# A change to a kernel

A Trainium2 kernel in raw Bass. Each change is traced through the code before it is run; then its result is given, and at the end why.

## The inputs

From the reference program:

~~~python
kernel_name = 'mk_gps_d1_gnn_r16_6ddc1e'
~~~

The reference program's inputs, by name, type and shape:

~~~text
x: float32 [6250, 256]
src: int32 [100000]
dst: int32 [100000]
L0_gnn_W1: float32 [256, 256]
L0_gnn_b1: float32 [256]
L0_gnn_W2: float32 [256, 256]
L0_gnn_att_src: float32 [256]
L0_gnn_att_dst: float32 [256]
L0_gnn_b2: float32 [256]
L0_mix_w_qkv: float32 [1536, 256]
L0_mix_w_out: float32 [256, 512]
L0_mix_b_out: float32 [256]
L0_ffn_Wg: float32 [256, 8]
L0_ffn_bg: float32 [8]
L0_ffn_W1: float32 [8, 256, 512]
L0_ffn_b1: float32 [8, 512]
L0_ffn_W2: float32 [8, 512, 256]
L0_ffn_b2: float32 [8, 256]
~~~

## The kernel

This version passes the check below. Parts that the changes do not touch are left out, as marked.

~~~python
import concourse.bass as bass
from concourse import mybir
from contextlib import ExitStack
F32 = mybir.dt.float32
BF16 = mybir.dt.bfloat16
I32 = mybir.dt.int32
ALU = mybir.AluOpType
ACT = mybir.ActivationFunctionType
AX = mybir.AxisListType
P = 128
N, D, E = 6250, 256, 100000
NB = 50
# ... lines 13 to 15 left out
TG = 7
TP = TG * P
NT = 784
GV = 8
NV = 832
NG = NV // GV
W = D + 2
HEADS, DH = 8, 64
INNER = HEADS * DH
NE, HID = 8, 512
# ... lines 26 to 32 left out
TB = 5
TT = TB * P
class Steps:
    def __init__(self, eng, sem, pace):
        self.eng, self.sem, self.pace, self.n, self.base = eng, sem, pace, 0, 0
    def add(self, ins):
        ins.then_inc(self.sem, 1)
        self.n += 1
    def last(self, plain=False):
        if self.n or not isinstance(self.base, int):
            hold(self.eng, self.sem, self.base + self.n, self.pace, plain)
    def loop(self, done, per):
        self.outer = (self.base, self.n, per)
        self.base, self.n = self.base + self.n + done * per, 0
    def end(self, bodies):
        base, n, per = self.outer
        assert self.n == per, (self.n, per)
        self.base, self.n = base, n + bodies * per
def hold(eng, sem, value, pace, plain=False):
    eng.wait_ge(sem, value)
    if not isinstance(value, int) and not plain:
        eng.sem_inc(pace, 1)
def layernorm(v, st, src, pitch, X, stats, sm, mean, rstd, act_root, root_done, apply=True):
# ... lines 56 to 81 left out
    with v.Fori(0, NB // TB) as i:
        for k in range(TB):
            ins = v.tensor_scalar(X[:, bass.ds(i * (TB * XP) + k * XP, D)],
                                  src[:, bass.ds(i * (TB * pitch) + k * pitch, D)], mean[:, bass.ds(i * TB + k, 1)], rstd[:, bass.ds(i * TB + k, 1)],
                                  ALU.subtract, ALU.mult)
        st.loop(i, 1)
        st.add(ins)
    st.end(NB // TB)
# ... lines 90 to 92 left out
def program(nc, x, src, dst, gW1, gb1, gW2, att_s, att_d, gb2, w_qkv, w_out, b_out, Wg, bg, fW1, fb1, fW2, fb2, out):
    ctx = ExitStack()
    def dram(name, shape, dt=F32):
        return nc.dram_tensor(name, shape, dt, kind="Internal").ap()
# ... lines 97 to 104 stand in the diff
    wm_rows = dram("wm_rows", (TP, 2 * P))
    ad_edge = dram("ad_edge", (TP * P + NP, 1))
    XS = dram("XS", (NTL * P, W))
    YS = dram("YS", ((2 * NP + NTL * P), D))
    with ctx:
# ... lines 110 to 117 left out
            def sem(name):
                sems.append(nc.alloc_semaphore(name=name))
                return sems[-1]
            return sem
        sb, pb, sem = mk(ctx)
        X = sb("X", [P, NB * XP])
        ACC = sb("ACC", [P, NB * W])
        ident = sb("ident", [P, P])
        iota_f = sb("iota_f", [P, P])
# ... lines 127 to 131 left out
        pace = {n: sem("pace_" + n) for n in ("act", "pe", "dve", "pool", "sp")}
        Xb = X[:, :].rearrange("p (b d) -> p b d", d=XP)
        Ab = ACC[:, :].rearrange("p (b d) -> p b d", d=W)
        edges = ctx.enter_context(ExitStack())
        sb, pb, sem = mk(edges)
        idx = sb("idx", [P, TP], I32)
        rel = sb("rel", [P, TP])
        blkv = sb("blkv", [1, TP], I32)
        tvI = sb("tvI", [P, TG], I32)
        blkS = sb("blkS", [P, TP], BF16)
        start = sb("start", [P, NB], I32)
        io_b = sb("io_b", [P, NB], BF16)
        with ExitStack() as sc:
            sb, pb, _ = mk(sc)
# ... lines 146 to 150 left out
            sT = sb("sT", [P, TG, P], I32)
            dT = sb("dT", [P, TG, P], I32)
            dF = sb("dF", [P, TG, P])
            sF = sb("sF", [P, TG, P])
            sE = sb("sE", [P, TP], I32)
# ... lines 156 to 167 stand in the diff
            tv = sb("tv", [P, TG])
# ... lines 169 to 197 stand in the diff
            e_in = sem("a_e_in")
            written = sem("a_written")
            tiles_out = sem("a_tiles_out")
            rows_in = sem("a_rows_in")
            ends_ready = sem("a_ends_ready")
            tv_ready = sem("a_tv_ready")
            bv_out = sem("a_bv_out")
            gathered = sem("a_gathered")
# ... lines 206 to 213 stand in the diff
            steps = sem("a_steps")
            low_ready = sem("a_low_ready")
            block = sc.enter_context(nc.Block())
            parts = NB // TB // 2
            def table_rows(eng, scale, i, first, sems):
                for k in range(TB):
                    ins = scale(ACC[:, bass.ds(i * (TB * W) + (first + k) * W, D)],
                                X[:, bass.ds(i * (TB * XP) + (first + k) * XP, D)],
                                dinv[:, bass.ds(i * TB + first + k, 1)])
                ins.then_inc(sems, 1)
            @block.gpsimd
            def _(g):
                g.memset(ident[:, :], 0.0).then_inc(consts, 1)
                g.iota(iota_f[:, :], [[1, P]], base=0, channel_multiplier=0,
# ... lines 228 to 250 stand in the diff
                for a, to in ((src, sT), (dst, dT)):
                    whole = (TG - 1) * P * P
                    left = (E - whole) // P
                    sp.dma_start(to[:, 0:TG - 1, :], a[0:whole].rearrange("(g t p) -> t g p", p=P, t=P)).then_inc(e_in, 16)
# ... lines 255 to 269 stand in the diff
                sp.dma_start(low_s.rearrange("(g t p) -> t g p", t=P, p=P), lowsB[:, :, :]).then_inc(written, 16)
                sp.wait_ge(a_blank, 1)
                sp.dma_start(ad_edge.rearrange("(p f) o -> p (f o)", p=P), blank[:, :]).then_inc(written, 16)
                sp.wait_ge(tv_ready, 2)
                sp.dma_start(blk_row.rearrange("(g t) -> t g", t=P), bvI[:, :], allow_slow_non_contiguous=True).then_inc(bv_out, 16)
                sp.wait_ge(bv_out, 80)
                sp.dma_start(blkv[:, :], blk_row.unsqueeze(0)).then_inc(bv_out, 16)
                for k in range(parts):
                    for j in range(2):
                        sp.wait_ge(y_ready[j], k + 1)
                        b = (j * parts + k) * TB
                        sp.dma_start(node_rows(table1)[:, b:b + TB, :], Ab[:, b:b + TB, 0:D]).then_inc(written, 16)
# ... lines 282 to 284 left out
            def _(a):
                body = slice(0, FULL * P)
# ... lines 287 to 293 left out
                with a.Fori(0, NB // TB) as i:
                    for k in range(TB):
                        rows_x = X[:, bass.ds(i * (TB * XP) + k * XP, D)]
                        ins = a.activation(rows_x, rows_x, ACT.Identity, bias=shift[:, bass.ds(i * TB + k, 1)],
                                           scale=rstd[:, bass.ds(i * TB + k, 1)])
                    ins.then_inc(normed, 1)
                a.wait_ge(root_in, 2)
                a.activation(sm[:, 1, :], sm[:, 0, :], ACT.Sqrt).then_inc(root_out, 1)
                a.wait_ge(normed, NB // TB)
                a.wait_ge(dinv_ready, 1)
                with a.Fori(0, parts) as i:
# ... lines 305 to 334 stand in the diff
                v.memset(Xb[:, FULL:NB, :], 0.0).then_inc(padded, 1)
# ... lines 336 to 348 stand in the diff
                st.last()
                v.tensor_copy(endF[:, 0:2, :], endI[:, :, :]).then_inc(ends_ready, 1)
                st.add(v.tensor_scalar(lowI[:, :, :], sT[:, :, :], P - 1, None, ALU.bitwise_and))
                st.last()
# ... lines 353 to 371 stand in the diff
                st.last()
                v.wait_ge(x_in, 32)
                layernorm(v, st, X, XP, X, stats, sm, mean[:, :], rstd[:, :], root_in, root_out, apply=False)
# ... lines 375 to 381 stand in the diff
                st.last()
                st.add(v.memset(dq[:, :], 0.0))
                st.last()
                st.add(v.tensor_tensor_scan(vs[:, :], tmp[:, :], dq[:, :], 0.0, ALU.add, ALU.add))
                st.last()
                st.add(v.tensor_tensor(vs[:, :], vs[:, :], tmp[:, :], ALU.subtract))
                st.last()
                st.add(v.tensor_tensor(tmp[:, :], rows[:, 0, :], vs[:, :], ALU.subtract))
                st.last()
                st.add(v.tensor_copy(dq[:, 0:1], tmp[:, 0:1]))
                st.add(v.tensor_tensor(dq[:, 1:TP], tmp[:, 1:TP], tmp[:, 0:TP - 1], ALU.subtract))
                st.last()
                for k in range(TG):
                    s = viota[:, k:k + 1]
                    st.add(v.tensor_scalar(tmp[:, :], vs[:, :], s, None, ALU.is_le, ALU.add,
                                           accum_out=tv[:, k:k + 1]))
                    st.add(v.scalar_tensor_tensor(rows[:, 0, :], vs[:, :], s, dq[:, :], ALU.is_le, ALU.mult,
                                                  accum_out=bv[:, k:k + 1]))
# ... lines 400 to 403 left out
                v.tensor_copy(tvI[:, :], tv[:, :]).then_inc(tv_ready, 1)
                st.add(v.tensor_scalar(tmp[:, 0:TG], bv[:, :], float(NB - 1), None, ALU.min))
                st.last()
# ... lines 407 to 455 stand in the diff
                st.last()
                st.last()
                v.sem_inc(dinv_ready, 1)
                v.wait_ge(normed, NB // TB)
                with v.Fori(0, parts) as i:
                    table_rows(v, lambda to, rows_x, d: v.tensor_scalar(to, rows_x, d, None, ALU.mult), i,
                               parts * TB, y_ready[1])
                st.last()
        def skewed(eng, stages, n=NB):
            lag = len(stages) - 1
            first = lag + lag % 2 + 2
            for step in range(first):
                for j, f in enumerate(stages):
                    if step >= j:
                        f(step - j, (step - j) % 2)
            with eng.Fori(first // 2, n // 2) as i:
                for h in range(2):
                    for j, f in enumerate(stages):
# ... lines 474 to 483 left out
        class Slots:
            def __init__(self, sc, tag, slots, table):
                sb, pb, sem = mk(sc)
# ... lines 487 to 504 left out
        def aggregate(slots, weighted, side=None):
# ... lines 506 to 509 left out
            def rounds(eng, body, name):
                before, make, after = side[name] if side else (None, lambda eng: [], None)
# ... lines 512 to 537 left out
            with ExitStack() as sc:
                sb, pb, sem = mk(sc)
# ... lines 540 to 552 left out
                def _(a):
                    a.wait_ge(extra, 1)
                    def fill(s, at):
                        if weighted:
                            a.copy(G[:, s, :, D + 1], ME[:, at])
                        a.copy(ring[:, s, :], idx[:, at]).then_inc(idx_ready, 1)
# ... lines 559 to 599 left out
                def _(v):
                    v.memset(G[:, :, :, D:W], 1.0).then_inc(extra, 1)
                    v.sem_inc(added, banks)
                    def onehots(s, at):
                        for k in range(GV):
                            if weighted:
                                ins = v.tensor_scalar(S[:, s % 2, k, :], iota_f[:, :], rel[:, at(k)], WE[:, at(k)],
                                                      ALU.is_equal, ALU.mult)
                            else:
                                ins = v.tensor_scalar(S[:, s % 2, k, :], iota_f[:, :], rel[:, at(k)], None,
                                                      ALU.is_equal)
                        ins.then_inc(onehot, 1)
                    onehots(0, lambda k: slice(k, k + 1))
                    regs = [v.alloc_register(name=f"{tag}block{k}") for k in range(GV)]
                    def body(g, step):
                        for s in range(SLOTS):
                            onehots(s + 1, lambda k: bass.ds(g * (SLOTS * GV) + (s + 1) * GV + k, 1))
                            v.load(regs, blkv[0:1, bass.ds(g * (SLOTS * GV) + s * GV, GV)])
                            for k in range(GV):
# ... lines 619 to 622 left out
                                v.tensor_tensor(o, o, ps[k % banks][:, 0:W], ALU.add).then_inc(added, 1)
# ... lines 624 to 626 left out
        def linear_attention(sc):
            sb, pb, sem = mk(sc)
# ... lines 629 to 657 left out
            turned = sem("m_turned")
# ... lines 659 to 687 left out
            def pe(t):
                def turn(n, par):
# ... lines 690 to 694 left out
                    ins.then_inc(turned, 1)
# ... lines 696 to 746 left out
            def dve_before(v):
                st = Steps(v, steps, pace["dve"])
                for n, (_, _, _, to, c, f) in enumerate(turns):
                    v.wait_ge(wt, n + 1)
                    v.tensor_copy(to[:, c, f * P:(f + 1) * P], pk[:, (n % 2) * 512:(n % 2) * 512 + P]).then_inc(wc, 1)
# ... lines 752 to 799 left out
        sb, pb, sem = mk(edges)
# ... lines 801 to 803 left out
        with ExitStack() as sc:
            sb, pb, sem = mk(sc)
# ... lines 806 to 809 left out
            junk = sb("junk", [P, D])
# ... lines 811 to 820 left out
            turned = sem("c_turned")
# ... lines 822 to 831 left out
            def _(sp):
                sp.dma_start(W1[:, :, :], gW1.rearrange("(k p) n -> p k n", p=P)).then_inc(w_in, 16)
                sp.dma_start(W2[:, :, 0:D], gW2.rearrange("(k p) n -> p k n", p=P)).then_inc(w_in, 16)
                sp.dma_start(att[:, 0, :], att_s.partition_broadcast(P)).then_inc(w_in, 16)
                sp.dma_start(att[:, 1, :], att_d.partition_broadcast(P)).then_inc(w_in, 16)
# ... lines 837 to 841 left out
                sp.dma_start(node_rows(table2), Ab[:, :, 0:D]).then_inc(saved, 16)
# ... lines 843 to 845 left out
            def _(g):
                g.memset(blank[:, :], 0.0).then_inc(blanked, 1)
                g.wait_ge(blanked, 1)
                g.memset(blank[:, D:D + 1], float(1 << 20)).then_inc(blanked, 1)
            @block.vector
            def _(v):
                v.wait_ge(w_in, 80)
                for j in range(2):
                    for k in range(2):
                        if j + k:
                            v.wait_ge(w_ready, 2 * j + k)
                        v.scalar_tensor_tensor(junk[:, :], W2[:, k, 0:D], 1.0, att[:, j, :], ALU.mult, ALU.mult,
                                               accum_out=W2[:, k, D + j:D + j + 1]).then_inc(w_ready, 1)
# ... lines 859 to 884 left out
            def _(t):
                t.wait_ge(w_ready, 4)
                def turn(n, par):
# ... lines 888 to 891 left out
                    ins.then_inc(turned, 1)
# ... lines 893 to 900 left out
                def xw(n, par):
                    hold(t, h_ready, n + 1, pace["pe"])
                    reuse(t, xw_out, n, pace["pe"])
                    for k in range(2):
                        ins = t.matmul(px[par][:, 0:W], HT[:, par, k, :], W2[:, k, :], start=(k == 0), stop=(k == 1))
                    ins.then_inc(xw_done, 1)
                skewed(t, [rest_step, turn, hidden, xw])
        with ExitStack() as sc:
            sb, pb, sem = mk(sc)
            def spare(k, n=1, dt=F32):
                return ACC[:, k * TP:(k + n) * TP]
            parts = sb("d_parts", [P, 3, NB], BF16)
            rest = sb("d_rest", [P, NB])
            LR = sb("d_LR", [P, 2, GV * P], BF16)
# ... lines 915 to 921 stand in the diff
            R = spare(11)[:, 0:2 * GV * NB].rearrange("p (h k b) -> p h k b", h=2, k=GV)
            row = ACC[0:1, 12 * TP:12 * TP + 5 * P].rearrange("p (k q) -> p k q", q=P)
            rw = ACC[0:1, 13 * TP - 2 * P:13 * TP + 8 * P].rearrange("p (k q) -> p k q", q=P)
            ZM = spare(9, 2).rearrange("p (j e) -> p j e", j=2)
            WV = spare(0, 2).rearrange("p (g e) -> p g e", e=2 * P)
            Z, M = ZM[:, 0, :], ZM[:, 1, :]
            pr = [pb(f"d_pr{i}", [P, 512]) for i in range(2)]
            pt = [pb(f"d_pt{i}", [P, 512]) for i in range(2)]
            pe = pb("d_pe", [P, 512])
            consts = sem("d_consts")
# ... lines 932 to 937 left out
            turned = sem("d_turned")
            copied = [sem("d_copied_act"), sem("d_copied_dve")]
            d_in = sem("d_d_in")
# ... lines 941 to 949 left out
            cleared = sem("d_cleared")
            steps = sem("d_steps")
            block = sc.enter_context(nc.Block())
# ... lines 953 to 959 stand in the diff
                    sp.dma_start(LR[:, h, :], low_s[bass.ds(i * (2 * GV * P) + h * (GV * P), GV * P)
                                                    ].partition_broadcast(P)).then_inc(low_in[h], 16)
                load(0, 0)
                load(0, 1)
                with sp.Fori(1, half // 2) as i:
# ... lines 965 to 974 left out
            def _(g):
                g.iota(pidx[:, :], [[0, 1]], base=0, channel_multiplier=1,
                       allow_small_or_imprecise_dtypes=True).then_inc(consts, 1)
# ... lines 978 to 986 left out
                g.memset(ACC[:, 2 * TP:9 * TP], 0.0).then_inc(cleared, 1)
                g.memset(ACC[:, 11 * TP:], 0.0).then_inc(cleared, 1)
                g.wait_ge(cleared, 2)
            @block.scalar
            def _(a):
                later.first_indices(a)
                for n in range(0, TG, 2):
                    a.wait_ge(turned, n + 1)
                    a.copy(Z[:, n * P:(n + 1) * P], pt[0][:, 0:P]).then_inc(copied[0], 1)
                a.wait_ge(e_ready, 2)
                a.activation(Z, Z, ACT.Exp).then_inc(w_ready, 1)
                for n in range(0, 2 * TG, 2):
                    a.wait_ge(turned, TG + n + 1)
                    a.copy(WE[:, (n // 2) * P:(n // 2 + 1) * P], pt[0][:, 0:P]).then_inc(copied[0], 1)
            @block.tensor
            def _(t):
# ... lines 1003 to 1022 left out
                for n in range(TG):
                    if n >= 2:
                        t.wait_ge(copied[n % 2], n // 2)
                    t.transpose(pt[n % 2][:, 0:P], vals[:, n::TG], ident[:, :]).then_inc(turned, 1)
                t.wait_ge(ends_ready, 2)
                for k in range(3):
                    ins = t.transpose(pe[0:1, k * P:(k + 1) * P], ends[:, 2 + k:3 + k], ident[:, :])
                ins.then_inc(ends_turned, 1)
                t.wait_ge(carry_ready, 1)
                for k in range(3):
                    ins = t.transpose(pe[:, 384 + k:385 + k], rw[:, k, :], ident[0:1, 0:1])
                ins.then_inc(ends_turned, 1)
                t.wait_ge(gathered, 16 * TG)
                t.wait_ge(copied[0], (TG + 1) // 2)
                t.wait_ge(copied[1], TG // 2)
                for n in range(2 * TG):
                    if n >= 2:
                        t.wait_ge(copied[n % 2], ((TG + 1) // 2, TG // 2)[n % 2] + n // 2)
                    t.transpose(pt[n % 2][:, 0:P], WV[:, n // 2, (n % 2) * P:(n % 2 + 1) * P],
                                ident[:, :]).then_inc(turned, 1)
            @block.vector
            def _(v):
# ... lines 1045 to 1051 stand in the diff
                st.last()
                st.add(v.tensor_copy(ends[:, 0:1], dF[:, 0:1]))
                st.add(v.tensor_copy(ends[:, 1:2], dF[:, TP - 1:TP]))
                st.add(v.tensor_tensor(rest[:, :], AS[:, :], parts[:, 0, :], ALU.subtract))
                st.add(v.tensor_tensor(same[:, 1:TP], dF[:, 1:TP], dF[:, 0:TP - 1], ALU.is_equal))
# ... lines 1057 to 1061 left out
                st.add(v.tensor_tensor(rest[:, :], rest[:, :], parts[:, 1, :], ALU.subtract))
# ... lines 1063 to 1066 left out
                v.wait_ge(consts, 1)
                def spread(i, h):
# ... lines 1069 to 1072 left out
                    v.tensor_tensor(OB[:, h, :, :],
                                    blkS[:, bass.ds(i * (2 * GV) + h * GV, GV)].unsqueeze(2).to_broadcast([P, GV, NB]),
                                    io_b[:, :].unsqueeze(1).to_broadcast([P, GV, NB]),
                                    ALU.is_equal).then_inc(lt_ready, 1)
                def pick(i, h):
                    hold(v, r_done, i * 2 + h + 1, pace["dve"])
                    hold(v, lt_ready, i * 2 + h + 1, pace["dve"])
                    v.tensor_tensor(R[:, h, :, :], pr[h][:, 0:GV * NB].rearrange("p (k b) -> p k b", b=NB),
                                    OB[:, h, :, :], ALU.mult).then_inc(picked, 1)
# ... lines 1082 to 1093 left out
                first, last = row[:, 0, :], row[:, 1, :]
# ... lines 1095 to 1116 left out
                for n in range(1, TG, 2):
                    v.wait_ge(turned, n + 1)
                    v.tensor_copy(Z[:, n * P:(n + 1) * P], pt[1][:, 0:P]).then_inc(copied[1], 1)
                v.wait_ge(copied[0], (TG + 1) // 2)
                v.wait_ge(copied[1], TG // 2)
# ... lines 1122 to 1163 left out
                v.tensor_tensor(Z, Z, M, ALU.subtract).then_inc(e_ready, 1)
                v.wait_ge(wm_out, 32)
                v.memset(ACC[:, 9 * TP:11 * TP], 0.0)
                for n in range(1, 2 * TG, 2):
                    v.wait_ge(turned, TG + n + 1)
                    v.tensor_copy(ME[:, (n // 2) * P:(n // 2 + 1) * P], pt[1][:, 0:P]).then_inc(copied[1], 1)
                v.wait_ge(turned, 3 * TG)
# ... lines 1171 to 1173 left out
        sb, pb, sem = mk(ctx)
        wgt = sb("wgt", [P, 2, NB])
        mean, rstd = dinv, AS
        with ExitStack() as sc:
            sb, pb, sem = mk(sc)
# ... lines 1179 to 1194 left out
            rows_in = [sem("f_rows_in0"), sem("f_rows_in1")]
            taken = sem("f_taken")
            turned = sem("f_turned")
# ... lines 1198 to 1208 left out
            def _(sp):
                sp.dma_start(brow[:, 0, :], gb2.partition_broadcast(P)).then_inc(w_in, 16)
                sp.dma_start(brow[:, 1, :], b_out.partition_broadcast(P)).then_inc(w_in, 16)
                def load(n, par):
                    if not isinstance(n, int) or n >= 2:
                        hold(sp, summed, n - 1, pace["sp"])
                    for rows, to in ((table2, XW), (x_pad, XR)):
                        sp.dma_start(to[:, par, :, :], rows[bass.ds(n * (2 * P), 2 * P), :].rearrange(
                            "(b l) c -> l b c", l=P)).then_inc(rows_in[par], 16)
# ... lines 1218 to 1246 left out
            def _(t):
                def turn(n, par):
# ... lines 1249 to 1254 left out
                    ins.then_inc(turned, 1)
                def mix(n, par):
                    hold(t, xt_ready, n + 1, pace["pe"])
                    reuse(t, summed, n, pace["pe"])
                    for b in range(2):
                        to = pm[par][:, b * D:(b + 1) * D]
# ... lines 1261 to 1324 left out
        sb, pb, sem = mk(g_all)
# ... lines 1326 to 1329 left out
        with ExitStack() as sc:
            sb, pb, sem = mk(sc)
# ... lines 1332 to 1340 left out
            tri = sb("g_tri", [P, NE, NE])
# ... lines 1342 to 1356 left out
            consts = sem("g_consts")
            taken = sem("g_taken")
            turned = sem("g_turned")
# ... lines 1360 to 1369 left out
            def _(sp):
                sp.dma_start(GW[:, :, :], Wg.rearrange("(k p) e -> p k e", p=P)).then_inc(w_in, 16)
                sp.dma_start(GB[:, :], bg.unsqueeze(0)).then_inc(w_in, 16)
# ... lines 1373 to 1379 left out
            def _(g):
                g.memset(tri[:, :, :], 1.0).then_inc(consts, 1)
                g.memset(ones[:, :], 1.0).then_inc(consts, 1)
                g.memset(upper[:, :], 1.0).then_inc(consts, 1)
                g.iota(token[:, :], [[P, NB]], base=0, channel_multiplier=1,
                       allow_small_or_imprecise_dtypes=True).then_inc(consts, 1)
                g.wait_ge(consts, 4)
                g.affine_select(out=tri[:, :, :], in_=tri[:, :, :], compare_op=ALU.is_gt, fill=0.0,
                                base=0, pattern=[[-1, NE], [1, NE]], channel_multiplier=0).then_inc(consts, 1)
                g.affine_select(out=upper[:, :], in_=upper[:, :], compare_op=ALU.is_gt, fill=0.0,
                                base=0, pattern=[[1, P]], channel_multiplier=-1).then_inc(consts, 1)
# ... lines 1391 to 1410 left out
            def _(t):
                t.wait_ge(w_in, 32)
                t.wait_ge(consts, 6)
                def turn(n, par):
# ... lines 1415 to 1420 left out
                    ins.then_inc(turned, 1)
                def gate(n, par):
                    hold(t, xt_ready, n + 1, pace["pe"])
                    reuse(t, sc_ready, n, pace["pe"])
                    for b in range(2):
                        to = pg[par][:, b * NE:(b + 1) * NE]
# ... lines 1427 to 1436 left out
            def _(v):
# ... lines 1438 to 1451 left out
                v.wait_ge(consts, 6)
# ... lines 1453 to 1522 left out
        with ExitStack() as sc:
            sb, pb, sem = mk(sc)
# ... lines 1525 to 1534 left out
            to = sb("h_to", [P, 2], I32)
# ... lines 1536 to 1541 left out
            consts = sem("h_consts")
            rows_in = [sem("h_rows_in0"), sem("h_rows_in1")]
            turned = sem("h_turned")
# ... lines 1545 to 1560 left out
            def _(sp):
                sp.dma_start(B1[:, :], fb1.rearrange("e h -> (e h)").partition_broadcast(P)).then_inc(b_in, 16)
                sp.dma_start(B2[:, :], fb2.rearrange("e h -> (e h)").partition_broadcast(P)).then_inc(b_in, 16)
                def load(n, par):
                    reuse(sp, turned, n, pace["sp"])
                    reuse(sp, to_ready, n, pace["sp"])
                    sp.dma_start(XR[:, par, :], XS[bass.ds(n * P, P), :]).then_inc(rows_in[par], 16)
                skewed(sp, [load], NTL)
            @block.gpsimd
            def _(g):
                g.iota(place[:, :], [[0, 1]], base=0, channel_multiplier=1,
                       allow_small_or_imprecise_dtypes=True).then_inc(consts, 1)
# ... lines 1573 to 1591 left out
            def _(t):
                reg1 = t.alloc_register(name="expert_up")
                reg2 = t.alloc_register(name="expert_down")
                def turn(n, par):
# ... lines 1596 to 1599 left out
                    ins.then_inc(turned, 1)
# ... lines 1601 to 1626 left out
            def _(v):
                reg1 = v.alloc_register(name="expert_b1")
                reg2 = v.alloc_register(name="expert_b2")
                v.wait_ge(consts, 1)
                v.wait_ge(b_in, 32)
                def target(n, par):
                    hold(v, rows_in[par], n * 8 + (16 if par == 0 else 8), pace["dve"])
                    if isinstance(n, int):
                        v.memset(own[:, 3:4], float(n * P)).then_inc(ids, 1)
                    else:
                        v.tensor_scalar(own[:, 3:4], own[:, 3:4], float(P), None, ALU.add).then_inc(ids, 1)
# ... lines 1638 to 1640 left out
                    v.tensor_tensor(own[:, 1:2], own[:, 0:1], XR[:, par, D + 1:D + 2], ALU.not_equal).then_inc(ids, 1)
# ... lines 1642 to 1665 left out
                def bias_y(n, par):
# ... lines 1667 to 1672 left out
                    v.tensor_copy(to[:, par:par + 1], later[:, 2, par:par + 1]).then_inc(kept3, 1)
# ... lines 1674 to 1676 left out
        with ExitStack() as sc:
            sb, pb, sem = mk(sc)
# ... lines 1679 to 1695 left out
            def _(a):
# ... lines 1697 to 1705 left out
                a.dma_start(out[last * P:FULL * P, :].rearrange("(b l) d -> l b d", l=P),
                            Ab[:, last:FULL, 0:D]).then_inc(stored, 16)
                a.dma_start(out[FULL * P:N, :], Ab[0:REST, FULL, 0:D]).then_inc(stored, 16)
# ... lines 1709 to 1711 left out
                def add(n, par):
                    acc = ACC[:, bass.ds(n * (TB * W), TB * W)].rearrange("p (b c) -> p b c", c=W)[:, :, 0:D]
                    hold(v, y_in[par], n * 16 + (32 if par == 0 else 16), pace["dve"])
                    v.tensor_tensor(acc, acc, YB[:, par, 0, :].rearrange("p (b d) -> p b d", d=D), ALU.add
                                    ).then_inc(half, 1)
                    hold(v, half, n + 1, pace["dve"])
                    v.tensor_tensor(acc, acc, YB[:, par, 1, :].rearrange("p (b d) -> p b d", d=D), ALU.add
                                    ).then_inc(added, 1)
# ... lines 1720 to 1737 left out
~~~

## The check

Each version is built for the chip and then run in the instruction-level simulator with its race detector on. The run must end, and the outputs must be finite and agree with the reference within bounds. A version can fail by a data race, a semaphore race, a deadlock, NaN or inf, wrong values, a read of memory that it has not written, or a refusal by the build. The simulator fills memory that was never written with NaN and refuses most reads of bytes that still belong to an earlier tile.

## Change 1, to the kernel above

~~~diff
--- before.py
+++ after.py
@@ -97,8 +97,8 @@
     x_pad = dram("x_pad", (NP, D))
     table1 = dram("table1", (NP, D))
     table2 = dram("table2", (NP, D))
-    src_rows = dram("src_rows", (TP, P), I32)
-    dst_rows = dram("dst_rows", (TP, P), I32)
+    src_rows = dram("src_rows", (TP, P))
+    dst_rows = dram("dst_rows", (TP, P))
     ends = dram("ends", (4, TP))
     blk_row = dram("blk_row", (TP,), I32)
     low_s = dram("low_s", (TP * P,), BF16)
@@ -156,12 +156,12 @@
             lowI = sb("lowI", [P, TG, P], I32)
             lowsB = sb("lowsB", [P, TG, P], BF16)
             blank = sb("blank", [P, TP + NB])
-            tri = sb("tri", [P, 2, P])
+            shifts = sb("shifts", [P, 2, P])
             deg = sb("deg", [P, NB])
             pre = sb("pre", [P, 4, NB])
             endI = sb("endI", [P, 2, TG], I32)
             endF = sb("endF", [P, 4, TG])
-            rows = sb("rows", [P, 2, TP])
+            rows = sb("rows", [P, 3, TP])
             vs = sb("vs", [P, TP])
             dq = sb("dq", [P, TP])
             tmp = sb("tmp", [P, TP])
@@ -169,29 +169,27 @@
             bv = sb("bv", [P, TG])
             bvI = sb("bvI", [P, TG], I32)
             viota = sb("viota", [P, TG])
-            srcV = sb("srcV", [P, TG, P], I32)
-            dstV = sb("dstV", [P, TG, P], I32)
             srcVf = sb("srcVf", [P, TG, P])
             dstVf = sb("dstVf", [P, TG, P])
-            dE = sb("dE", [P, TP], I32)
-            blkD = sb("blkD", [P, TP], BF16)
-            lowE = sb("lowE", [P, TP], BF16)
-            blkEi = sb("blkEi", [P, TP], I32)
-            io_l = sb("io_l", [P, P], BF16)
-            OL = sb("OL", [P, 2, GV, P], BF16)
-            OB = sb("OB", [P, 2, GV, NB], BF16)
-            zero = sb("zero", [P, P], BF16)
+            node = sb("node", [P, NB])
+            tiles = sb("tiles", [P, NB])
+            tilesI = sb("tilesI", [P, NB], I32)
+            before = sb("before", [P, NB])
+            first = sb("first", [P, NB + 1])
+            junk = sb("junk_a", [P, P])
+            ahead = ACC[:, 0:NB * P].rearrange("p (b e) -> p b e", e=P)
             tp = [pb(f"tpA{i}", [P, 512]) for i in range(2)]
-            hist = pb("hist", [P, 512])
-            psum = pb("pre_psum", [P, 512])
-            deg_ready = sem("a_deg_ready")
+            nxt = pb("a_nxt", [P, 512])
+            tiles_ready = sem("a_tiles_ready")
+            ahead_in = sem("a_ahead_in")
+            first_ready = sem("a_first_ready")
             shift = sb("shift", [P, NB])
             pad_out = sem("a_pad_out")
             norm_ready = sem("a_norm_ready")
             normed = sem("a_normed")
             dinv_ready = sem("a_dinv_ready")
             a_blank = sem("a_blank")
-            prefixed = sem("a_prefixed")
+            next_done = sem("a_next_done")
             consts = sem("a_consts")
             padded = sem("a_padded")
             x_in = sem("a_x_in")
@@ -206,8 +204,6 @@
             vf_ready = sem("a_vf_ready")
             turned = sem("a_turned")
             copied = sem("a_copied")
-            oh_ready = sem("a_oh_ready")
-            oh_used = sem("a_oh_used")
             root_in = sem("a_root_in")
             root_out = sem("a_root_out")
             y_ready = [sem("a_y_ready_act"), sem("a_y_ready_dve")]
@@ -228,23 +224,32 @@
                        allow_small_or_imprecise_dtypes=True).then_inc(consts, 1)
                 g.iota(viota[:, :], [[P, TG]], base=0, channel_multiplier=1,
                        allow_small_or_imprecise_dtypes=True).then_inc(consts, 1)
-                g.memset(zero[:, :], 0.0).then_inc(consts, 1)
-                g.memset(tri[:, :, :], 1.0).then_inc(consts, 1)
+                g.memset(shifts[:, :, :], 0.0).then_inc(consts, 1)
+                g.iota(node[:, :], [[P, NB]], base=0, channel_multiplier=1,
+                       allow_small_or_imprecise_dtypes=True).then_inc(consts, 1)
                 g.iota(pre[:, 3, :], [[P, NB]], base=TP * P, channel_multiplier=1,
                        allow_small_or_imprecise_dtypes=True).then_inc(consts, 1)
                 g.memset(blank[:, :], 0.0).then_inc(a_blank, 1)
                 g.wait_ge(consts, 6)
-                g.affine_select(out=tri[:, 0, :], in_=tri[:, 0, :], compare_op=ALU.is_gt, fill=0.0,
-                                base=0, pattern=[[1, P]], channel_multiplier=-1).then_inc(consts, 1)
+                g.affine_select(out=shifts[:, 0, :], in_=shifts[:, 0, :], compare_op=ALU.not_equal, fill=1.0,
+                                base=-1, pattern=[[-1, P]], channel_multiplier=1).then_inc(consts, 1)
+                g.affine_select(out=shifts[:, 1, :], in_=shifts[:, 1, :], compare_op=ALU.not_equal, fill=1.0,
+                                base=P - 1, pattern=[[-1, P]], channel_multiplier=P).then_inc(consts, 1)
                 g.affine_select(out=ident[:, :], in_=ident[:, :], compare_op=ALU.not_equal, fill=1.0,
                                 base=0, pattern=[[-1, P]], channel_multiplier=1).then_inc(consts, 1)
                 g.wait_ge(tiles_out, 32)
                 g.wait_ge(tv_ready, 1)
                 for k in range(TG):
-                    for rows_d, to in ((src_rows, srcV), (dst_rows, dstV)):
+                    for rows_d, to in ((src_rows, srcVf), (dst_rows, dstVf)):
                         g.indirect_dma_start(to[:, k, :], None, rows_d[:, :],
                                              bass.IndirectOffsetOnAxis(ap=tvI[:, k:k + 1], axis=0)
                                              ).then_inc(gathered, 16)
+                for b in range(NB):
+                    if b % 10 == 0:
+                        g.wait_ge(tiles_ready, b // 10 + 1)
+                    g.indirect_dma_start(ahead[:, b, :], None, dst_rows[:, :],
+                                         bass.IndirectOffsetOnAxis(ap=tilesI[:, b:b + 1], axis=0)
+                                         ).then_inc(ahead_in, 16)
             @block.sync
             def _(sp):
                 sp.wait_ge(padded, 4)
@@ -255,15 +260,15 @@
                     sp.dma_start(to[0:left, TG - 1, :], a[whole:whole + left * P].rearrange("(t p) -> t p", p=P)).then_inc(e_in, 16)
                     sp.dma_start(to[left:left + 1, TG - 1, 0:E - whole - left * P],
                                  a[whole + left * P:E].unsqueeze(0)).then_inc(e_in, 16)
-                sp.wait_ge(e_in, 96)
-                sp.dma_start(src_rows.rearrange("(g t) p -> t g p", t=P), sT[:, :, :]).then_inc(tiles_out, 16)
-                sp.dma_start(dst_rows.rearrange("(g t) p -> t g p", t=P), dT[:, :, :]).then_inc(tiles_out, 16)
                 sp.wait_ge(ends_ready, 1)
                 for k in range(4):
                     sp.dma_start(ends[k, :].rearrange("(g t) -> t g", t=P), endF[:, k, :], allow_slow_non_contiguous=True).then_inc(bv_out, 16)
                 sp.wait_ge(bv_out, 64)
-                for k in range(2):
-                    sp.dma_start(rows[:, k, :], ends[k, :].partition_broadcast(P)).then_inc(rows_in, 16)
+                for k, row in enumerate((0, 1, 3)):
+                    sp.dma_start(rows[:, k, :], ends[row, :].partition_broadcast(P)).then_inc(rows_in, 16)
+                sp.wait_ge(vf_ready, 2)
+                sp.dma_start(src_rows.rearrange("(g t) p -> t g p", t=P), sF[:, :, :]).then_inc(tiles_out, 16)
+                sp.dma_start(dst_rows.rearrange("(g t) p -> t g p", t=P), dF[:, :, :]).then_inc(tiles_out, 16)
                 sp.wait_ge(x_in, 32)
                 sp.dma_start(node_rows(x_pad), Xb[:, :, 0:D]).then_inc(pad_out, 16)
                 sp.wait_ge(low_ready, 1)
@@ -305,30 +310,20 @@
                     table_rows(a, lambda to, rows_x, d: a.activation(to, rows_x, ACT.Copy, scale=d), i, 0, y_ready[0])
             @block.tensor
             def _(t):
-                t.wait_ge(consts, 8)
-                t.wait_ge(vf_ready, 1)
-                for n in range(2 * TG):
+                t.wait_ge(consts, 9)
+                t.wait_ge(vf_ready, 2)
+                for n in range(TG):
                     if n >= 2:
                         t.wait_ge(copied, n - 1)
-                    part = dF if n < TG else sF
-                    t.transpose(tp[n % 2][:, 0:P], part[:, n % TG, :], ident[:, :]).then_inc(turned, 1)
-                t.matmul(hist[:, 0:NB], zero[:, :], zero[:, 0:NB], start=True, stop=False)
-                with t.Fori(0, NT // GV // 2) as i:
-                    for h in range(2):
-                        t.wait_ge(oh_ready, i * 2 + h + 1)
-                        for k in range(GV):
-                            mm = t.matmul(hist[:, 0:NB], OL[:, h, k, :], OB[:, h, k, :], start=False, stop=False)
-                        mm.then_inc(oh_used, 1)
-                t.matmul(hist[:, 0:NB], zero[:, :], zero[:, 0:NB], start=False, stop=True
-                         ).then_inc(oh_used, 1)
+                    t.transpose(tp[n % 2][:, 0:P], sF[:, n, :], ident[:, :]).then_inc(turned, 1)
                 t.wait_ge(vf_ready, 3)
                 for n in range(2 * TG):
                     part = dstVf if n < TG else srcVf
-                    t.wait_ge(copied, 2 * TG + n - 1)
+                    t.wait_ge(copied, TG + n - 1)
                     t.transpose(tp[n % 2][:, 0:P], part[:, n % TG, :], ident[:, :]).then_inc(turned, 1)
-                t.wait_ge(deg_ready, 1)
-                t.matmul(psum[:, 0:NB], tri[:, 0, :], deg[:, :], start=True, stop=True)
-                t.matmul(psum[:, 64:64 + NB], tri[:, 1, :], deg[:, :], start=True, stop=True).then_inc(prefixed, 1)
+                t.wait_ge(first_ready, 1)
+                t.matmul(nxt[:, 0:NB], shifts[:, 0, :], first[:, 0:NB], start=True, stop=False)
+                t.matmul(nxt[:, 0:NB], shifts[:, 1, :], first[:, 1:NB + 1], start=False, stop=True).then_inc(next_done, 1)
             @block.vector
             def _(v):
                 st = Steps(v, steps, pace["dve"])
@@ -336,13 +331,11 @@
                 v.memset(sT[:, TG - 1, :], 0).then_inc(padded, 1)
                 v.memset(dT[:, TG - 1, :], NP - 1).then_inc(padded, 1)
                 v.memset(eps_t[:, :], EPS).then_inc(padded, 1)
-                st.add(v.memset(Ab[:, :, D:W], 0.0))
                 v.wait_ge(e_in, 96)
                 st.add(v.tensor_copy(dF[:, :, :], dT[:, :, :]))
                 st.last()
                 st.add(v.tensor_copy(endF[:, 2, :], dF[:, :, 0]))
-                st.add(v.tensor_copy(sF[:, :, :], sT[:, :, :]))
-                st.last()
+                v.tensor_copy(sF[:, :, :], sT[:, :, :]).then_inc(vf_ready, 1)
                 v.tensor_copy(endF[:, 3, :], dF[:, :, P - 1]).then_inc(vf_ready, 1)
                 st.add(v.tensor_scalar(endI[:, 0, :], dT[:, :, 0], 7, None, ALU.arith_shift_right))
                 st.add(v.tensor_scalar(endI[:, 1, :], dT[:, :, P - 1], 7, None, ALU.arith_shift_right))
@@ -353,19 +346,12 @@
                 st.add(v.tensor_copy(lowsB[:, :, :], lowI[:, :, :]))
                 st.last()
                 v.sem_inc(low_ready, 1)
-                for n in range(2 * TG):
+                for n in range(TG):
                     v.wait_ge(turned, n + 1)
-                    to = (dE if n < TG else sE)[:, (n % TG) * P:(n % TG + 1) * P]
-                    v.tensor_copy(to, tp[n % 2][:, 0:P]).then_inc(copied, 1)
-                v.wait_ge(copied, 2 * TG)
-                v.wait_ge(consts, 8)
-                st.add(v.tensor_scalar(blkEi[:, :], dE[:, :], 7, None, ALU.arith_shift_right))
-                st.add(v.tensor_scalar(dE[:, :], dE[:, :], P - 1, None, ALU.bitwise_and))
-                st.add(v.tensor_copy(io_l[:, :], iota_f[:, :]))
+                    v.tensor_copy(sE[:, n * P:(n + 1) * P], tp[n % 2][:, 0:P]).then_inc(copied, 1)
+                v.wait_ge(copied, TG)
+                v.wait_ge(consts, 9)
                 st.add(v.tensor_copy(io_b[:, :], iota_f[:, 0:NB]))
-                st.last()
-                st.add(v.tensor_copy(lowE[:, :], dE[:, :]))
-                st.add(v.tensor_copy(blkD[:, :], blkEi[:, :]))
                 st.add(v.tensor_scalar(sE[:, :], sE[:, :], 7, None, ALU.arith_shift_right))
                 st.last()
                 st.add(v.tensor_copy(blkS[:, :], sE[:, :]))
@@ -375,7 +361,7 @@
                 st.add(v.scalar_tensor_tensor(shift[:, :], mean[:, :], -1.0, rstd[:, :], ALU.mult, ALU.mult))
                 st.last()
                 v.sem_inc(norm_ready, 1)
-                v.wait_ge(rows_in, 32)
+                v.wait_ge(rows_in, 48)
                 st.add(v.tensor_tensor(tmp[:, :], rows[:, 1, :], rows[:, 0, :], ALU.subtract))
                 st.last()
                 st.add(v.tensor_scalar(tmp[:, :], tmp[:, :], 1.0, None, ALU.add))
@@ -407,49 +393,52 @@
                 v.tensor_copy(bvI[:, :], tmp[:, 0:TG]).then_inc(tv_ready, 1)
                 st.add(v.tensor_scalar(bv[:, :], bv[:, :], float(P), None, ALU.mult))
                 st.last()
-                def onehots(h, at):
-                    v.tensor_tensor(OL[:, h, :, :], lowE[:, at].unsqueeze(2).to_broadcast([P, GV, P]),
-                                    io_l[:, :].unsqueeze(1).to_broadcast([P, GV, P]), ALU.is_equal)
-                    v.tensor_tensor(OB[:, h, :, :], blkD[:, at].unsqueeze(2).to_broadcast([P, GV, NB]),
-                                    io_b[:, :].unsqueeze(1).to_broadcast([P, GV, NB]),
-                                    ALU.is_equal).then_inc(oh_ready, 1)
-                for h in range(2):
-                    onehots(h, slice(h * GV, (h + 1) * GV))
-                with v.Fori(1, NT // GV // 2) as i:
-                    for h in range(2):
-                        hold(v, oh_used, i * 2 + h - 1, pace["dve"])
-                        onehots(h, bass.ds(i * (2 * GV) + h * GV, GV))
+                for b in range(0, NB, 10):
+                    with v.Fori(b // 5, b // 5 + 2) as i:
+                        for k in range(5):
+                            ins = v.tensor_scalar(tmp[:, :], rows[:, 2, :], node[:, bass.ds(i * 5 + k, 1)], None, ALU.is_lt,
+                                                  ALU.add, accum_out=tiles[:, bass.ds(i * 5 + k, 1)])
+                        st.loop(i - b // 5, 1)
+                        st.add(ins)
+                    st.end(2)
+                    st.last()
+                    v.tensor_copy(tilesI[:, b:b + 10], tiles[:, b:b + 10]).then_inc(tiles_ready, 1)
                 v.wait_ge(gathered, 32 * TG)
-                st.add(v.tensor_copy(dstVf[:, :, :], dstV[:, :, :]))
-                v.tensor_copy(srcVf[:, :, :], srcV[:, :, :]).then_inc(vf_ready, 1)
-                st.last()
+                v.wait_ge(vf_ready, 2)
                 for k in range(TG):
                     ins = v.tensor_scalar(dstVf[:, k, :], dstVf[:, k, :], bv[:, k:k + 1], None, ALU.subtract)
                 ins.then_inc(vf_ready, 1)
                 for n in range(2 * TG):
-                    v.wait_ge(turned, 2 * TG + n + 1)
+                    v.wait_ge(turned, TG + n + 1)
                     to = (rel if n < TG else idx)[:, (n % TG) * P:(n % TG + 1) * P]
                     v.tensor_copy(to, tp[n % 2][:, 0:P]).then_inc(copied, 1)
-                v.wait_ge(oh_used, NT // GV + 1)
-                v.tensor_copy(deg[:, :], hist[:, 0:NB]).then_inc(deg_ready, 1)
-                v.wait_ge(deg_ready, 1)
+                v.wait_ge(ahead_in, 16 * NB)
+                st.last()
+                with v.Fori(0, NB // TB) as i:
+                    for k in range(TB):
+                        ins = v.tensor_scalar(junk[:, :], ACC[:, bass.ds(i * (TB * P) + k * P, P)],
+                                              node[:, bass.ds(i * TB + k, 1)], None, ALU.is_lt, ALU.add,
+                                              accum_out=before[:, bass.ds(i * TB + k, 1)])
+                    st.loop(i, 1)
+                    st.add(ins)
+                st.end(NB // TB)
+                st.add(v.memset(first[:, NB:NB + 1], 0.0))
+                st.last()
+                st.add(v.memset(Ab[:, :, D:W], 0.0))
+                v.scalar_tensor_tensor(first[:, 0:NB], tiles[:, :], float(P), before[:, :], ALU.mult, ALU.add
+                                       ).then_inc(first_ready, 1)
+                v.wait_ge(next_done, 1)
+                v.wait_ge(first_ready, 1)
+                st.add(v.tensor_tensor(deg[:, :], nxt[:, 0:NB], first[:, 0:NB], ALU.subtract))
+                st.last()
+                st.add(v.tensor_scalar(deg[:, :], deg[:, :], 0.0, None, ALU.max))
+                st.last()
                 st.add(v.tensor_scalar(pre[:, 2, :], deg[:, :], 0.5, None, ALU.is_lt))
-                st.add(v.memset(pre[:, 0, :], 0.0))
-                st.last()
-                v.wait_ge(prefixed, 1)
-                st.add(v.tensor_copy(pre[:, 1, :], psum[:, 64:64 + NB]))
-                st.last()
-                st.add(v.tensor_tensor_scan(pre[:, 0, :], pre[:, 1, :], pre[:, 0, :], 0.0, ALU.add, ALU.add))
-                st.last()
-                st.add(v.tensor_tensor(pre[:, 0, :], pre[:, 0, :], pre[:, 1, :], ALU.subtract))
-                st.last()
-                st.add(v.tensor_tensor(pre[:, 0, :], pre[:, 0, :], psum[:, 0:NB], ALU.add))
-                st.last()
-                st.add(v.tensor_tensor(pre[:, 1, :], pre[:, 3, :], pre[:, 0, :], ALU.subtract))
+                st.add(v.tensor_tensor(pre[:, 1, :], pre[:, 3, :], first[:, 0:NB], ALU.subtract))
                 st.last()
                 st.add(v.tensor_tensor(pre[:, 1, :], pre[:, 1, :], pre[:, 2, :], ALU.mult))
                 st.last()
-                st.add(v.tensor_tensor(start[:, :], pre[:, 0, :], pre[:, 1, :], ALU.add))
+                st.add(v.tensor_tensor(start[:, :], first[:, 0:NB], pre[:, 1, :], ALU.add))
                 v.tensor_scalar(sm[:, 0, :], deg[:, :], 1.0, None, ALU.add).then_inc(root_in, 1)
                 v.wait_ge(root_out, 2)
                 st.add(v.reciprocal(dinv[:, :], sm[:, 1, :]))
@@ -915,7 +904,6 @@
             LT = sb("d_LT", [P, 2, GV * P], BF16)
             OB = sb("d_OB", [P, 2, GV, NB], BF16)
             pidx = sb("d_pidx", [P, 1])
-            dI = sb("d_dI", [P, TP], I32)
             ends = sb("d_ends", [P, 5])
             cr = sb("d_cr", [P, 3])
             vals, same, SF, SB, first_run, last_run, FW, BW, ADe = (spare(k) for k in range(9))
@@ -953,7 +941,7 @@
             half = NT // GV
             @block.sync
             def _(sp):
-                sp.dma_start(dI[:, :], dst_rows.rearrange("(p g) t -> p (g t)", g=TG)).then_inc(d_in, 16)
+                sp.dma_start(FW, dst_rows.rearrange("(p g) t -> p (g t)", g=TG)).then_inc(d_in, 16)
                 def load(i, h):
                     if not isinstance(i, int):
                         hold(sp, lt_ready, i * 2 + h - 1, pace["sp"])
@@ -1045,7 +1033,6 @@
                 st = Steps(v, steps, pace["dve"])
                 v.wait_ge(d_in, 16)
                 dF = FW
-                st.add(v.tensor_copy(dF, dI[:, :]))
                 st.add(v.tensor_copy(parts[:, 0, :], AS[:, :]))
                 st.add(v.memset(same, 0.0))
                 st.add(v.memset(vals, 0.0))
~~~

### Trace

1. Diff, in order.
 - DRAM `src_rows`, `dst_rows` become F32.
 - SBUF: `tri` becomes `shifts`, `rows` grows to 3 rows. `srcV`, `dstV`, `dE` and the one-hot buffers go. `node`, `tiles`, `tilesI`, `before`, `first`, `junk` and `ahead` (ACC columns 0..6399) arrive.
 - PSUM: `hist` and `psum` go, `nxt` arrives. The semaphores change to match.
 - GpSimd: new constants, float gathers, 50 `ahead` gathers.
 - SP: `rows` gets 3 broadcasts, tile stores move after `vf_ready` 2.
 - PE: 7 then 14 transposes, then two shift matmuls.
 - DVE: histogram replaced by counting; the memset of `Ab[:, :, D:W]` moves late.
 - Phase d: `dI` goes, SP loads `FW` directly.

2. Space. Removed per partition: `srcV`/`dstV` 7168 B, `dE` and `blkEi` 7168, `OL` 4096, and more. Added: 3584 for `rows` and about 1.5 KiB of small tiles. SBUF shrinks, and PSUM loses one bank.

3. Constants. Increments before the wait: ident, iota_f, viota, shifts memset, node, pre[3] = 6, matching `g.wait_ge(consts, 6)`. Three selects follow, giving 9, which PE and DVE await. `shifts[0]` fills 1 where k - m - 1 = 0, so k = m+1. `shifts[1]` fills where 128k + 127 - m = 0, only k=0, m=127. With out[m] = sum over k, `nxt[m,b]` is first[m+1,b], and for m=127 it is first[0,b+1]. This is the next node.

4. Float tiles. `sF` is copied with `vf_ready` 1 and `endF[:, 3]` gives 2. `dF` was complete at the `st.last()` before. SP waits for 2, then stores both, F32 to F32, so no cast on an SP DMA. The dropped SP wait on `e_in` 96 is carried by DVE, which waits on it before making `dF`. Does SP read `endF` row 3 ready? `ends_ready` is incremented by a later instruction of the same DVE queue, after its step wait.

5. Order of waits. SP needs only DVE for `ends_ready` and `vf_ready` 2. DVE needs `rows_in` 48, three broadcasts of 16. GpSimd needs `tiles_out` 32 and `tv_ready` 1, then `tiles_ready` 1..5. DVE raises all five before it waits for `gathered` 224. No cycle appears.

6. PE banks `tp`. Stage 1: n=0,1 free; n=2 waits `copied` 1; n=6 writes tp[0] after 5. Stage 2 n=0 writes tp[0] and waits `copied` TG-1 = 6, but the last tp[0] copy is number 7. TG is odd, so is this an overwrite? PE first waits `vf_ready` 3, which DVE raises after its own `v.wait_ge(copied, TG)`. Copy 7 has landed. n=1 waits 7 for tp[1] (copy 6); n=2 waits 8 for tp[0] (copy 8); n=13 waits 19 for tp[1], whose prior copy (stage 2 n=11) is 7+12 = 19. DVE waits `turned` 8..21; PE yields 7+14 = 21. Closed.

7. Tile count loops. b=0 runs i=0,1 and columns 0..9; b=20 runs i=4,5 and columns 20..29; b=40 runs i=8,9 and columns 40..49. Each trip adds one step, and `st.end(2)` sees n = per = 1, then adds 2. `st.last()` holds an integer value before `tilesI` is copied. `tmp` is overwritten after the `bvI` copy read it: a write after read on DVE's FIFO queue, where the Trainium skill (VectorE: DVE Perf Modes) says the next op, if held, does not start until the pipe empties. The skill's stale case is read after write, and here those have step waits. `rows[:, 2]` is never overwritten; `node` is ready by `consts` 9.

8. Index bounds. Pads have dst NP-1 = 6399, and tile 895 ends in it. Node values reach 6399, and 6399 < 6399 is false, so tiles is at most 782, below TP=896. With 100000 edges, 781 full tiles and 32 real entries in tile 781: for node 6300 tiles = 781, before = 32, first = 99968 + 32 = 100000. Node 0 gives 0. Sorted dst is already relied on by prefix starts into the edge order.

9. `ahead` gathers. GpSimd waits `tiles_ready` b//10+1 before each group; later `tilesI` writes touch other columns. All 50 add 800, and DVE waits `16 * NB` = 800, the full count as the skill's DMA page (Bandwidth & Descriptors) requires. Each of 128 columns of all 50 blocks is written, so no unwritten byte is read. ACC has 12900 columns, enough for 6400.

10. ACC reuse. The `before` loop reads 50 windows: i=0 columns 0..639, i=5 3200.., i=9 up to 6399. The `st.last()` after `first[:, NB]` waits for that loop, then `Ab[:, :, D:W]` is zeroed. ACT and DVE table rows write ACC only after `dinv_ready`, later than several step waits. Together they refill 0:D and D:W of all blocks. No early ACC user appears in the printed lines.

11. Gathered indices. The removed copies from `dstV` are replaced by direct gathers into `dstVf`; the wait for 224 precedes the in-place subtract. `srcVf` is ordered for PE through `vf_ready` 3, and the int conversion happens in the PSUM copy to `idx`.

12. Degree. `first` and its zero column are complete before `first_ready` 1. PE writes `nxt` with start on the first matmul only, same 50 columns; DVE waits `next_done`. One PSUM input and one SBUF input is legal. Node 6399 gives 0 - 100000, clamped to 0. Formerly it counted 352 pads; now its start is TP*P+6399, inside `ad_edge`. It is beyond N=6250; whether pads leak into global sums rests on hidden lines, but the pad row already carried such sums. The matmul carries integers to 100000 in fp32 with unit weights, one nonzero product each.

13. Phase d. `FW` is ACC columns 6*TP..7*TP. DVE waits `d_in` 16 before reading. Does `g.memset(ACC[:, 2 * TP:9 * TP], 0.0)` race with the load? Its preceding waits are left out, but that clear had to follow DVE's use of `FW` already, which now follows `d_in`. The load starts in a new block, where `same` and `vals` in ACC are written with no other wait than the one for `d_in`.

14. Weighing: no certain fault emerges. The riskiest new access is stage 2 n=0 into tp[0] with a wait of 6, closed by `v.wait_ge(copied, TG)` ahead of `vf_ready` 3. The next is the ACC overlay, closed by `ahead_in` 800 and the step waits. Residual risk lies in the pad node's changed degree and hidden lines. A pass is forecast.

Verdict before the run: it passes the check (chance of passing: 82 in 100).

### Result

The version failed with a data race.

~~~text
RaceCondition: Single-core race (core 0)
WRITE(tmp) without proper synchronization with prior op WRITE(tmp) which is DVE instruction #111, but this WRITE is only synchronized with DVE instructions through #110.
Prior Instruction I-736 : DVE TensorScalarPtr out=[dt.float32@tmp_set:[[896, 128], [1, 896]], dt.float32@tiles_set:R[DVE_tmp_734][[50, 128], [1, 1]]] in=[dt.float32@rows_set+1792:[[2688, 128], [1, 896]], dt.float32@node_set:R[DVE_tmp_737][[50, 128], [1, 1]]] op0=AluOpType.is_lt reverse0=False op1=AluOpType.add reverse1=False apply_transpose=False is_tensor_scalar_addr=False is_scalar_tensor_tensor=False is_tensor_tensor_scan=False negate_second_output=False 
Current Instruction I-745 : DVE TensorScalarPtr out=[dt.float32@tmp_set:[[896, 128], [1, 896]], dt.float32@tiles_set:R[DVE_tmp_743][[50, 128], [1, 1]]] in=[dt.float32@rows_set+1792:[[2688, 128], [1, 896]], dt.float32@node_set:R[DVE_tmp_746][[50, 128], [1, 1]]] op0=AluOpType.is_lt reverse0=False op1=AluOpType.add reverse1=False apply_transpose=False is_tensor_scalar_addr=False is_scalar_tensor_tensor=False is_tensor_tensor_scan=False negate_second_output=False 
~~~

## Trying a fix

The message names two neighbouring DVE instructions, I-736 and I-745. Both are the `is_lt` `tensor_scalar` that counts into `tiles`: both read `rows` at offset 1792 (`rows[:, 2, :]`) and write all 896 columns of `tmp`. The prior one is DVE #111; the later write is synchronized only through #110. The five bodies of the new tile-count loop share `tmp` with no wait between them, and only the fifth increments `steps`; `st.last()` comes after both trips. The accumulator columns differ, the elementwise output does not. The older count over `viota` waits in `st.last()` on every pass, so its writes of `tmp` and of `rows[:, 0, :]` are ordered. The new count into `before` repeats the slip on `junk`. Every reuse needs a completed predecessor. Alternating by `k % 2` would still leave equal writes with no wait between them; a step wait before each count covers every pair.

~~~diff
--- before.py
+++ after.py
@@ -395,12 +395,8 @@
                 st.last()
                 for b in range(0, NB, 10):
-                    with v.Fori(b // 5, b // 5 + 2) as i:
-                        for k in range(5):
-                            ins = v.tensor_scalar(tmp[:, :], rows[:, 2, :], node[:, bass.ds(i * 5 + k, 1)], None, ALU.is_lt,
-                                                  ALU.add, accum_out=tiles[:, bass.ds(i * 5 + k, 1)])
-                        st.loop(i - b // 5, 1)
-                        st.add(ins)
-                    st.end(2)
-                    st.last()
+                    for k in range(b, b + 10):
+                        st.add(v.tensor_scalar(tmp[:, :], rows[:, 2, :], node[:, k:k + 1], None, ALU.is_lt,
+                                               ALU.add, accum_out=tiles[:, k:k + 1]))
+                        st.last()
                     v.tensor_copy(tilesI[:, b:b + 10], tiles[:, b:b + 10]).then_inc(tiles_ready, 1)
                 v.wait_ge(gathered, 32 * TG)
@@ -415,12 +411,8 @@
                 v.wait_ge(ahead_in, 16 * NB)
                 st.last()
-                with v.Fori(0, NB // TB) as i:
-                    for k in range(TB):
-                        ins = v.tensor_scalar(junk[:, :], ACC[:, bass.ds(i * (TB * P) + k * P, P)],
-                                              node[:, bass.ds(i * TB + k, 1)], None, ALU.is_lt, ALU.add,
-                                              accum_out=before[:, bass.ds(i * TB + k, 1)])
-                    st.loop(i, 1)
-                    st.add(ins)
-                st.end(NB // TB)
+                for k in range(NB):
+                    st.add(v.tensor_scalar(junk[:, :], ahead[:, k, :], node[:, k:k + 1], None, ALU.is_lt, ALU.add,
+                                           accum_out=before[:, k:k + 1]))
+                    st.last()
                 st.add(v.memset(first[:, NB:NB + 1], 0.0))
                 st.last()
~~~

Each count now increments `steps` and is waited for before the next one writes `tmp` or `junk`, so both chains of equal writes are ordered. Unrolling makes every column and wait value a plain integer: `tiles` and `before` still get all 50 columns, and `Steps` adds 50 for each instead of 10. No space is added. The remaining risk is a later fault that the first stop hid, likeliest in phase d's direct load of `FW` or the `ACC` overlay. Chance of passing: 80 in 100.

The patched version passed the check.

The run confirms that a step wait between counts clears the report and that no later fault follows. It tested both hunks together, and not on a chip. The patch orders the equal writes, which is what the check asked for, and gives up both rolled loops. The counts it computes are the same; what no printed line reads is the scratch whose writes it orders. "Every reuse needs a completed predecessor" holds in the `viota` loop too: its `st.last()` waits on every pass before `tmp` is rewritten. No other printed place needs mending.

## Why change 1 failed

The rule that decides comes from the message: two DVE instructions that write the same bytes need a wait or an explicit drain between them, queue order notwithstanding. In the older `viota` loop the `st.last()` of every pass stood between two writes of `tmp`, and the kernel before the change had neither of the two new loops.

On a chip the old form looks harmless. The full-width output is scratch that no printed line reads before it is rewritten; the counts go to separate columns. The VectorE page of the Trainium skill also says the next op starts only when the pipe empties, though one that is not held starts earlier. That page warns that the gap is no visibility fence, but its measured cases are reads after writes. Only the checker objects.

The trace in hindsight. Step 7 went wrong. It wrote "`tmp` is overwritten after the `bvI` copy read it: a write after read", and added that the read-after-write cases "have step waits". It examined the first write against an earlier read and never the five writes against each other. It used the pipeline gap as ordering, though the page it cited denies that the gap is a fence.

Step 10 visited the second loop and missed the same pattern in `junk[:, :]`, written five times per trip over ten trips. That would likely be reported too, but no run tested it alone; the patched version waits after each of its 50 counts.

Step 8 put `tiles` at most at 782, which is loose by one. Tile 781 ends in pad 6399, which is never below a node, so the maximum is 781. The bound still holds. Step 14 ranked a PSUM bank that was properly closed as the riskiest access.

To carry over. When an instruction with `accum_out` is repeated in a loop, check its discarded full-width output as a write: if repeats share a fixed scratch buffer, this checker wants a wait or an explicit drain between them even on one engine. The same holds for any two DVE writes of the same bytes. The `viota` loop passes because its `st.last()` puts such a wait in every pass.
